# A change to a kernel

A Trainium2 kernel in raw Bass. Each change is traced through the code before it is run; then its result is given, and at the end why.

## The inputs

From the reference program:

~~~python
kernel_name = 'mk_perceiver_d1_seqx_r4_7b0d8c'
~~~

The reference program's inputs, by name, type and shape:

~~~text
x: float32 [32, 32, 256]
ctx_1024: float32 [32, 257, 256]
L0_xattn_Wq: float32 [1024, 256]
L0_xattn_bq: float32 [1024]
L0_xattn_Wk: float32 [1024, 256]
L0_xattn_bk: float32 [1024]
L0_xattn_Wv: float32 [1024, 256]
L0_xattn_bv: float32 [1024]
L0_xattn_Wo: float32 [256, 1024]
L0_xattn_bo: float32 [256]
L0_attn_Wq: float32 [256, 256]
L0_attn_Wk: float32 [256, 256]
L0_attn_Wv: float32 [256, 256]
L0_attn_Wo: float32 [256, 256]
L0_ffn_gate_w: float32 [8, 256]
L0_ffn_w_gate: float32 [8, 256, 352]
L0_ffn_w_up: float32 [8, 256, 352]
L0_ffn_w_down: float32 [8, 352, 256]
L0_ffn_sw_gate: float32 [256, 704]
L0_ffn_sw_up: float32 [256, 704]
L0_ffn_sw_down: float32 [704, 256]
~~~

## The kernel

This version passes the check below. Parts that the changes do not touch are left out, as marked.

~~~python
from contextlib import ExitStack
import numpy as np
import concourse.bass as bass
from concourse import mybir
F32 = mybir.dt.float32
F32R = mybir.dt.float32r
ALU = mybir.AluOpType
ACT = mybir.ActivationFunctionType
AX = mybir.AxisListType
P = 128
D = 256
KC = D // P
B, T = 32, 32
NK = 257
NKP = NK + 1
H, DK = 16, 64
HP = H // 2
LH, LD = 16, 16
LV = LD + 2
GB = 8
NG = B // GB
GR = GB * T
RT = GR // P
ROWS = B * T
TILES = ROWS // P
E, FE = 8, 352
SHARED_TILES = -(-2 * FE // P)
# ... lines 28 to 33 stand in the diff
LN_EPS = 1e-5
EPS = 1e-6
ROUTE_SCALE = 2.5
U_QP, U_ATT, U_O = 0, 16, 20
NU = 21
# ... lines 39 to 41 left out
NEXT = ("xn1", "qb")
LINEAR = ("xn2", "lq", "lk", "v", "sc0", "pv0", "sc1", "pv1", "ot", "y")
FULL = LINEAR + ("xn1", "qb", "xn3", "log", "ct")
LAST = LINEAR + ("xn3", "log", "ct")
WITH_HIGH = ("xn1", "xn2", "lq", "lk", "ot", "xn3")
TAIL = 2 * GB
# ... lines 48 to 55 stand in the diff
    def before(self, u):
        return self.base + self.units.index(u)
    def high(self, u):
        return self.base_high + self.highs.index(u) + 1
    def at(self, slot):
        return [u for u in self.units if SLOT[u] == slot]
def side_of(g):
    if isinstance(g, int):
        assert g == 0
# ... lines 65 to 71 stand in the diff
    def add(self, ins):
        ins.then_inc(self.sem, 1)
        self.n += 1
    def wait(self):
        self.eng.wait_ge(self.sem, self.base + self.n)
# ... lines 77 to 79 left out
def build(nc, a, out):
    ctx = ExitStack()
    with ctx:
        def sem(name):
            return ctx.enter_context(nc.semaphore(name))
        place = {"at": 16512}
        def at(offset, name, shape, dt):
            return nc.alloc_sbuf_tensor_at(name, shape, dt, offset=offset)
        def sb(name, shape, dt):
            offset = place["at"]
            place["at"] = (offset + int(np.prod(shape[1:])) * 4 + 31) // 32 * 32
            return at(offset, name, shape, dt)
        ident = sb("ident", [P, P], F32)
# ... lines 93 to 108 left out
        comb = sb("comb", [P, RT, E], F32)
        PHASE = place["at"]
        bqk = sb("bqk", [H, 1], F32)
        wqb_h = sb("wqb_h", [P, KC, H], F32R)
        wqb_l = sb("wqb_l", [P, KC, H], F32R)
# ... lines 114 to 123 left out
        xg = sb("xg", [P, RT, D], F32)
# ... lines 125 to 127 left out
        vaug = sb("vaug", [P, RT, LH, LV], F32)
# ... lines 129 to 132 left out
        SF = place["at"]
        fm = sb("fm", [P, 2, KC, GR], F32)
        combT = at(SF, "combT", [E, GR], F32)
        qb_sb = at(SF + 1024, "qb_sb", [H, GR], F32)
        SA = place["at"]
        x2s = at(SA, "x2s", [P, 2, KC, GR], F32R)
        am = at(SA, "am", [P, RT, LH, T], F32)
# ... lines 140 to 157 left out
        RA = place["at"]
# ... lines 159 to 167 left out
        RB = RA + 16384
# ... lines 169 to 178 left out
        cl_h = at(RB + 50176, "cl_h", [B, D], F32R)
        cl_l = at(RB + 51200, "cl_l", [B, D], F32R)
        bk_sb = at(RB + 52224, "bk_sb", [P, HP], F32)
        bkd = at(RB + 52288, "bkd", [P, HP, H], F32)
        wqb = at(RB + 52800, "wqb", [P, KC, H], F32)
# ... lines 184 to 206 stand in the diff
        ft_d = nc.dram_tensor("xt_scratch", [NG, P, 2, KC, GR], F32).ap()
        cb_d = nc.dram_tensor("comb_scratch", [E, FE // CB, ROWS], F32).ap()
        def bank3(i, n):
            return ps[:, i, :].rearrange("p (n c) -> p n c", n=n)
        def head(t, h):
            return t[:, :, :, T * h:T * h + T]
        def by_batch(ap):
            return ap.rearrange("p k (b q) -> p k b q", q=T)
        def diag(ap, j):
            flat = ap.rearrange("p a h -> p (a h)")
            return flat[:, j:j + (HP - 1) * (H + 2) + 1:H + 2]
        def groups(eng, body):
# ... lines 219 to 230 stand in the diff
        setup_pe = sem("setup_pe")
        setup_dve = sem("setup_dve")
        whi = sem("weight_high")
# ... lines 234 to 243 left out
        made = sem("unit_made")
        high = sem("unit_high")
        drained = sem("unit_drained")
        side_made = sem("side_unit_made")
        side_high = sem("side_unit_high")
        side_drained = sem("side_unit_drained")
# ... lines 250 to 273 left out
        logit_sub = sem("logits_less_max")
        logit_exp = sem("logits_exp")
        comb_ready = sem("comb_ready")
        x2_stored = sem("x2_stored")
        x3_stored = sem("xt_stored")
        cb_stored = sem("comb_stored")
        ft_ld = sem("ffn_xT_loaded")
        fx_ld = sem("ffn_x_loaded")
        comb_ld = [sem(f"comb_loaded{s}") for s in range(2)]
        fw_ld = [sem(f"ffn_weights_loaded{s}") for s in range(2)]
        fw_split = sem("ffn_weights_split")
        gu_made = sem("gate_up_made")
        silu_done = sem("silu_done")
        h_mid = sem("h_unweighted_done")
        h_done = sem("h_done")
        h_hi = sem("h_high")
        h_lo = sem("h_low")
        down_done = sem("down_done")
# ... lines 292 to 295 left out
        def f32(ap):
            return ap.bitcast(F32)
        N_CONST = 5
        NUNITS = 2 * FTILES
# ... lines 300 to 309 left out
        LN_LAST = 2 + 3 * (NG - 1)
        block = ctx.enter_context(nc.Block())
        @block.sync
        def _(sp):
# ... lines 314 to 318 left out
            sp.dma_start(xn[:], a["x"][0:GR, :].rearrange("(r p) d -> p r d", p=P)).then_inc(xn_ld, 16)
# ... lines 320 to 326 left out
            sp.dma_start(xg[:], a["x"][0:GR, :].rearrange("(r p) d -> p r d", p=P)).then_inc(xg_ld, 16)
            sp.wait_ge(wlo, 1)
            for j, src in enumerate((cl_h, cl_h, cl_l)):
                sp.dma_start(c3_d[:, j, :], f32(src[:])).then_inc(c3_stored, 16)
            sp.wait_ge(c3_stored, 48)
            with sp.Fori(0, NG) as g:
# ... lines 333 to 337 left out
                for b in range(GB + 1):
# ... lines 339 to 343 left out
                    if b > 0:
                        sp.wait_ge(cn_split, 2 * n)
                        sp.dma_start(cn_raw[:], a["ctx"][bass.ds(n - 1, 1), 0:2 * P, :].rearrange(
                            "o (k p) d -> p (o k) d", p=P)).then_inc(cn_ld, 16)
                        s = (b - 1) % 2
# ... lines 349 to 366 stand in the diff
                    r = j * 2 + s
                    t = r + SHARED_TILES
                    sp.wait_ge(fw_split, 2 * (t - 1))
                    sp.dma_start(fw_raw[s][:], a["ffn"][bass.ds(t, 1)].rearrange("o p w -> p (o w)")
                                 ).then_inc(fw_ld[s], 16)
                    sp.wait_ge(h_done, 2 * (t - 1))
                    for k in range(P // CB):
                        sp.dma_start(cw[s][CB * k:CB * (k + 1), :],
                                     cb_d.rearrange("e r t -> (e r) t")[bass.ds(r * (P // CB) + k, 1), :]
                                     .partition_broadcast(CB).rearrange("p o t -> p (o t)")
                                     ).then_inc(comb_ld[s], 16)
# ... lines 378 to 383 left out
        def _(pool):
            def round_high(dst, src):
                return nc.gpsimd.tensor_tensor(dst, src, zero[:, 0:1].broadcast_to(list(src.shape)), ALU.add)
# ... lines 387 to 390 left out
            st.link(nc.gpsimd.affine_select(out=ident[:], in_=ident[:], compare_op=ALU.not_equal, fill=1.0,
                                            base=0, pattern=[[-1, P]], channel_multiplier=1))
# ... lines 393 to 398 left out
            st.link(nc.gpsimd.affine_select(out=lower[:], in_=lower[:], compare_op=ALU.is_gt, fill=0.0,
                                            base=0, pattern=[[1, E], [-1, E]], channel_multiplier=0))
            for t in (wv_h, wv_l):
                nc.gpsimd.memset(f32(t[:, :, :, DK:2 * DK]), 0.0).then_inc(ct_split, 1)
            nc.gpsimd.memset(vaug[:, :, :, LD:LD + 1], 1.0).then_inc(cn_split, 2)
            nc.gpsimd.memset(vaug[:, :, :, LD + 1:LV], 0.0).then_inc(scores_made, 4)
            nc.gpsimd.memset(combT[:], 0.0).then_inc(u_made, 4)
            nc.gpsimd.memset(rsm[:], 0.0).then_inc(x2_stored, 16)
            nc.gpsimd.memset(rank[:], 0.0).then_inc(x3_stored, 16)
            nc.gpsimd.memset(comb[:], 0.0).then_inc(cb_stored, 16)
# ... lines 409 to 412 left out
            def head_queries(r, g, side):
                pool.wait_ge(f_sum, g + 1)
                if r:
                    pool.wait_ge(side_made, side.count("sc0"))
                nc.gpsimd.tensor_tensor(qx[1][:], fm[:, 0, 1, None, r * P:(r + 1) * P].broadcast_to([P, LH // KC, P]),
                                        of_head[:, :, None].broadcast_to([P, LH // KC, P]), ALU.mult
                                        ).then_inc(f_ready, 1)
            def split_ct(n):
# ... lines 421 to 423 left out
                round_high(flat[0], flat[2]).then_inc(ct_split, 1)
                pool.wait_ge(ct_split, 2 * n + 3)
                nc.gpsimd.tensor_tensor(flat[1], flat[2], f32(flat[0]), ALU.subtract).then_inc(ct_split, 1)
            def split_cn(n):
# ... lines 428 to 430 left out
                round_high(flat[0], flat[2]).then_inc(cn_split, 1)
                pool.wait_ge(cn_split, 2 * n + 3)
                nc.gpsimd.tensor_tensor(flat[1], flat[2], f32(flat[0]), ALU.subtract).then_inc(cn_split, 1)
            root(1)
            def group(g):
# ... lines 436 to 444 left out
                for b in range(GB):
# ... lines 446 to 450 left out
                    if b == 3 and full:
                        head_queries(1, g - 1, side)
                    if b == 5:
                        root(ln + 1)
                    if b == 6 and full:
                        root(ln + 2)
# ... lines 457 to 481 stand in the diff
                return nc.scalar.activation(dst, src, ACT.Identity)
            act.wait_ge(weight_ld[0], 32)
            copy(cl_h[:], cl_raw[:]).then_inc(whi, 1)
            act.wait_ge(const_ld, 16 * N_CONST)
            copy(gate_h[:], gateT[:]).then_inc(whi, 1)
            for i, (hi, raw) in enumerate((
# ... lines 488 to 492 left out
                copy(hi, raw).then_inc(whi, 1)
            act.wait_ge(setup_dve, 4)
            copy(wqb_h[:], wqb[:]).then_inc(whi, 1)
# ... lines 496 to 502 stand in the diff
                    act.wait_ge(side_drained, side.count(u))
                    act.dma_start(qb_d[bass.ds(g, 1)].rearrange("o h r -> (o h) r"), qb_sb[:]
                                  ).then_inc(qb_stored, 16)
                elif u == "xn2":
                    act.wait_ge(x3_stored, 16 * (g + 1))
                    copy(x2s[:, 0], src).then_inc(side_high, 1)
                elif u in ("lq", "lk"):
                    nc.scalar.activation(fa[:, int(u == "lk")], src, ACT.Abs).then_inc(side_high, 1)
# ... lines 511 to 516 left out
                elif u == "ot":
                    copy(ot_h[:], src).then_inc(side_high, 1)
                elif u == "y":
                    act.wait_ge(side_drained, side.count(u))
                    act.dma_start(x2_d[bass.ds(g * GR, GR), :].rearrange("(r p) d -> p r d", p=P), xg[:]
                                  ).then_inc(x2_stored, 16)
# ... lines 523 to 528 stand in the diff
                    act.wait_ge(logit_sub, g + 1)
                    nc.scalar.activation(rl[:], rl[:], ACT.Exp).then_inc(logit_exp, 1)
                elif u == "ct":
                    act.wait_ge(side_drained, side.count(u))
                    act.dma_start(cb_d[:, :, bass.ds(g * GR, GR)],
                                  combT[:, None, :].broadcast_to([E, FE // CB, GR])).then_inc(cb_stored, 16)
            side_unit(FIRST_SIDE, "xn1", 0)
            side_unit(FIRST_SIDE, "qb", 0)
            def group(g):
                side = side_of(g)
                def high_part(u, dst, src, bias=None):
                    act.wait_ge(made, g * NU + u + 1)
# ... lines 541 to 544 left out
                if len(side.units) > 2:
                    act.wait_ge(made, g * NU)
# ... lines 547 to 564 left out
                def slot(k):
                    for u in side.at(k):
                        side_unit(side, u, g + 1 if u in NEXT else g - 1)
                    if k == 9:
                        if len(side.units) > 2:
                            act.wait_ge(side_made, side.count("ot"))
                        act.dma_start(xn[:], a["x"][bass.ds((g + 1) * GR, GR), :].rearrange(
                            "(r p) d -> p r d", p=P)).then_inc(xn_ld, 16)
                    if k == 15 and len(side.units) > 2:
                        act.wait_ge(x2_stored, 16 * (g + 1))
# ... lines 575 to 582 left out
                for b in range(GB):
                    for k in range(2):
                        act.wait_ge(pt_made, g * (3 * GB) + 3 * b + k + 1)
                        copy(pt_h[:, k, :], ps[:, 4 + k, :]).then_inc(pt_hi, 1)
                    act.wait_ge(pt_made, g * (3 * GB) + 3 * b + 3)
                    copy(pl3[:], ps[0:3, UB, :]).then_inc(pt_hi, 1)
# ... lines 589 to 591 left out
                    for dt in range(KC):
                        act.wait_ge(u_made, g * (2 * GB) + 4 + 2 * b + dt + 1)
                        copy(qu_h[:, dt, b, :], ps[:, UB, :]).then_inc(u_hi, 1)
# ... lines 595 to 597 left out
                for i in range(4):
                    high_part(U_ATT + i, [at_h[:, 2 * i + k, :] for k in range(2)],
                              [bank3(ATT_BANK[i], 2)[:, k, :] for k in range(2)],
                              [bv_sb[:, 2 * i + k:2 * i + k + 1] for k in range(2)])
# ... lines 602 to 622 stand in the diff
        @block.vector
        def _(dve):
            V = nc.vector
# ... lines 626 to 634 left out
            def row_stats(steps, x):
                for r in range(RT):
                    steps.add(V.bn_stats(stats[:, r, :], x[:, r, :]))
                steps.wait()
                steps.add(V.memset(lnt[:, 3, :], 0.0))
                for r in range(RT):
                    steps.add(V.bn_aggr(mv[:, r, :], stats[:, r, :]))
                steps.wait()
                V.tensor_scalar(lnt[:, 0, :], mv[:, :, 1], LN_EPS, None, ALU.add).then_inc(ln_var, 1)
            def normalize_rows(steps, n, x):
                dve.wait_ge(ln_y, n)
                steps.link(V.tensor_tensor(lnt[:, 3, :], lnt[:, 2, :], lnt[:, 2, :], ALU.mult))
                steps.link(V.tensor_tensor(lnt[:, 3, :], lnt[:, 3, :], lnt[:, 0, :], ALU.mult))
                steps.link(V.tensor_scalar(lnt[:, 3, :], lnt[:, 3, :], -0.5, 1.5, ALU.mult, ALU.add))
                steps.link(V.tensor_tensor(lnt[:, 3, :], lnt[:, 2, :], lnt[:, 3, :], ALU.mult))
                for r in range(RT):
                    V.tensor_scalar(xn[:, r, :], x[:, r, :], mv[:, r, 0:1], lnt[:, 3, r:r + 1],
                                    ALU.subtract, ALU.mult).then_inc(xn_ready, 1)
            def features(g):
                dve.wait_ge(f_ln, g + 1)
                fl = [t[:].rearrange("p j k r -> p (j k r)") for t in (fm, fa)]
                V.scalar_tensor_tensor(fl[0], fl[0], EPS, fl[1], ALU.add, ALU.add).then_inc(f_sum, 1)
                dve.wait_ge(f_sum, g + 1)
            def head_queries(r):
                V.tensor_tensor(qx[0][:], fm[:, 0, 0, None, r * P:(r + 1) * P].broadcast_to([P, LH // KC, P]),
# ... lines 660 to 666 stand in the diff
                    dve.wait_ge(side_made, side.count(u))
                if u in ("xn1", "xn2", "xn3", "ot"):
# ... lines 669 to 675 stand in the diff
                        dve.wait_ge(cb_stored, 16 * (g + 1))
                        dve.wait_ge(qb_stored, 16 * (g + 2))
                    V.tensor_scalar(fm[:, int(u == "lk")], src, 0.0, None, ALU.max).then_inc(side_drained, 1)
                elif u == "v":
# ... lines 680 to 691 stand in the diff
                                    den[:, 1, r, :, None].broadcast_to([P, LH, LD]), ALU.mult
                                    ).then_inc(side_drained, 1)
                elif u == "y":
                    V.tensor_tensor(xg[:], src, xg[:], ALU.add).then_inc(side_drained, 1)
# ... lines 696 to 706 stand in the diff
                V.tensor_copy(rsm[:, 3, :], rsm[:, 0, :]).then_inc(logit_sub, 1)
            def route(steps, g):
                dve.wait_ge(logit_exp, g + 1)
                steps.link(V.tensor_reduce(rsm[:, 1, :], rl[:], AX.X, ALU.add))
                steps.link(V.reciprocal(rsm[:, 1, :], rsm[:, 1, :]))
                steps.link(V.tensor_tensor(rl[:], rl[:], wide(rsm[:, 1, :]), ALU.mult))
                of_e = rl[:, :, :, None].broadcast_to([P, RT, E, E])
                of_f = rl[:, :, None, :].broadcast_to([P, RT, E, E])
                steps.add(V.tensor_tensor(rgt[:], of_f, of_e, ALU.is_gt))
                steps.link(V.tensor_tensor(req[:], of_f, of_e, ALU.is_equal))
                steps.link(V.tensor_tensor(req[:], req[:], lower[:, None].broadcast_to([P, RT, E, E]), ALU.mult))
                steps.link(V.tensor_tensor(rgt[:], rgt[:], req[:], ALU.add))
                steps.link(V.tensor_reduce(rank[:], rgt[:], AX.X, ALU.add))
                steps.link(V.tensor_scalar(rank[:], rank[:], 1.5, None, ALU.is_lt))
                steps.link(V.tensor_tensor(rl[:], rl[:], rank[:], ALU.mult))
                steps.link(V.tensor_reduce(rsm[:, 2, :], rl[:], AX.X, ALU.add))
                steps.link(V.tensor_scalar(rsm[:, 2, :], rsm[:, 2, :], 1e-20, None, ALU.add))
                steps.link(V.reciprocal(rsm[:, 2, :], rsm[:, 2, :]))
                steps.link(V.tensor_scalar(rsm[:, 2, :], rsm[:, 2, :], ROUTE_SCALE, None, ALU.mult))
                V.tensor_tensor(comb[:], rl[:], wide(rsm[:, 2, :]), ALU.mult).then_inc(comb_ready, 1)
# ... lines 727 to 732 left out
            V.tensor_tensor(cl_l[:], cl_raw[:], f32(cl_h[:]), ALU.subtract).then_inc(wlo, 1)
            dve.wait_ge(whi, 2)
            V.tensor_tensor(gate_l[:], gateT[:], f32(gate_h[:]), ALU.subtract).then_inc(wlo, 1)
# ... lines 736 to 739 left out
            for i, (lo_, raw, hi) in enumerate((
# ... lines 741 to 746 left out
                V.tensor_tensor(lo_, raw, f32(hi), ALU.subtract).then_inc(wlo, 1)
            side_unit(first, FIRST_SIDE, "xn1", 0)
            side_unit(first, FIRST_SIDE, "qb", 0)
            def group(g):
# ... lines 751 to 757 left out
                def low_part(u, dst, src, hi, bias=None):
                    dve.wait_ge(high, g * N_HIGH + HIGH_OF[u])
                    for k in range(len(dst)):
                        if bias is None:
                            ins = V.tensor_tensor(dst[k], src[k], f32(hi[k]), ALU.subtract)
                        else:
                            ins = V.scalar_tensor_tensor(dst[k], src[k], bias[k], f32(hi[k]), ALU.add, ALU.subtract)
# ... lines 765 to 772 left out
                for i in range(QU):
                    dve.wait_ge(q_high, g * QU + i + 1)
                    for k in range(2):
                        hp = 2 * i + k
                        ins = V.scalar_tensor_tensor(q_l[:, hp, :], bank3(i, 2)[:, k, :], bq_sb[:, hp:hp + 1],
# ... lines 778 to 810 left out
                for b in range(GB):
# ... lines 812 to 827 left out
                    elif full:
                        dve.wait_ge(side_made, side.count("xn1"))
                        normalize_rows(steps, ln + 2, xg)
                    for dt in range(KC):
                        dve.wait_ge(u_hi, g * (2 * GB) + 2 * b + dt + 1)
                        V.tensor_tensor(qu_l[:, dt, b, :], ps[:, UB, :], f32(qu_h[:, dt, b, :]),
                                        ALU.subtract).then_inc(u_lo, 1)
# ... lines 835 to 851 left out
                dve.wait_ge(made, g * NU + U_O + 1)
                V.tensor_tensor(xg[:], bank3(O_BANK, RT), xg[:], ALU.add).then_inc(drained, 1)
                dve.wait_ge(drained, g * NU + U_O + 1)
                assert steps.n == (DVE_G if full else DVE_0), (full, steps.n)
            dve.wait_ge(c3_stored, 48)
            groups(dve, group)
# ... lines 858 to 899 stand in the diff
            dve.wait_ge(fx_ld, 16)
            for r in range(TILES):
                if r % 2 == 0:
                    dve.wait_ge(fy_made, r // 2 + 1)
                V.tensor_tensor(fy[:, r, :], ps[:, 4 + r // 2, (r % 2) * D:(r % 2 + 1) * D], fx[:, r, :],
                                ALU.add).then_inc(fy_ready, 1)
        @block.tensor
        def _(pe):
            mm = nc.tensor.matmul
            def mm3(dst, w, x, start, stop):
                mm(dst, w[0], x[0], start=start, stop=False)
                mm(dst, w[0], x[1], start=False, stop=False)
                return mm(dst, w[1], x[0], start=False, stop=stop)
# ... lines 913 to 935 left out
            def side_waits(side, u, g, ln):
                if u != side.units[0] or side is not FIRST_SIDE:
                    pe.wait_ge(side_drained, side.before(u))
                if u in ("xn1", "xn2", "xn3"):
                    pe.wait_ge(xn_ready, RT * ln)
                elif u in ("sc0", "sc1"):
                    pe.wait_ge(f_ready, 4 * g + 2 * int(u[2]) + 2)
# ... lines 943 to 955 stand in the diff
                elif u == "v":
                    for r in range(RT):
                        w = slice(r * P, (r + 1) * P)
                        for kc in range(KC):
                            ins = mm3(bank[:, r * D:(r + 1) * D], (x2s[:, 0, kc, w], x2s[:, 1, kc, w]),
                                      (lw_h[:, 2, kc, :], lw_l[:, 2, kc, :]), kc == 0, kc == 1)
                elif u in ("sc0", "sc1"):
                    r = int(u[2])
# ... lines 964 to 977 stand in the diff
                elif u == "y":
                    for r in range(RT):
                        w = slice(r * P, (r + 1) * P)
                        for kc in range(KC):
                            ins = mm3(bank[:, r * D:(r + 1) * D], (ot_h[:, kc, w], ot_l[:, kc, w]),
                                      (lw_h[:, 3, kc, :], lw_l[:, 3, kc, :]), kc == 0, kc == 1)
                elif u == "log":
                    for r in range(RT):
                        w = slice(r * P, (r + 1) * P)
                        for kc in range(KC):
                            ins = mm3(bank[:, r * E:(r + 1) * E], (x2s[:, 0, kc, w], x2s[:, 1, kc, w]),
# ... lines 989 to 995 stand in the diff
            pe.wait_ge(wlo, 9)
            pe.wait_ge(setup_dve, 5)
            side_waits(FIRST_SIDE, "qb", 0, 1)
            side_unit(FIRST_SIDE, "qb")
            pe.wait_ge(side_drained, 2)
# ... lines 1001 to 1011 left out
            def group(g):
# ... lines 1013 to 1025 left out
                for h in range(H):
                    if full and h == 1:
                        pe.wait_ge(drained, g * NU)
                    if full and h == 3:
                        pe.wait_ge(side_drained, side.base)
                    if h >= 4:
                        pe.wait_ge(drained, g * NU + U_QP + h - 3)
                    pe.wait_ge(q_drained, g * QU + h // 4 + 1)
                    rows = slice(DK * (h % 2), DK * (h % 2) + DK)
# ... lines 1035 to 1039 left out
                    ins.then_inc(made, 1)
# ... lines 1041 to 1077 left out
                for b in range(GB):
# ... lines 1079 to 1087 left out
                    for dt in range(KC):
                        units = side.at(2 * b + dt)
                        def waits():
                            for u in units:
                                side_waits(side, u, g + 1 if u in NEXT else g - 1, lns.get(u))
# ... lines 1093 to 1104 left out
                for i in range(4):
                    if i == 3:
                        pe.wait_ge(drained, g * NU + U_ATT + 1)
# ... lines 1108 to 1115 left out
                    ins.then_inc(made, 1)
# ... lines 1117 to 1120 left out
                pe.wait_ge(drained, g * NU + U_ATT + 4)
                for r in range(RT):
                    w = slice(r * P, (r + 1) * P)
                    for hp in range(HP):
                        ins = mm3(ps[:, O_BANK, r * D:(r + 1) * D], (at_h[:, hp, w], at_l[:, hp, w]),
                                  (wo_h[:, hp, :], wo_l[:, hp, :]), hp == 0, hp == HP - 1)
# ... lines 1127 to 1164 stand in the diff
                    ins = nc.tensor.transpose(ps[:, 4 + r // 2, (r % 2) * D + dt * P:(r % 2) * D + (dt + 1) * P],
                                              fo[:, dt, r * P:(r + 1) * P], ident[:])
                if r % 2:
                    ins.then_inc(fy_made, 1)
def kernel(**inputs):
# ... lines 1170 to 1179 left out
    def tiles(gate, up, down):
# ... lines 1181 to 1186 left out
        rows = _np.zeros((128 * n, 256), down.dtype)
# ... lines 1188 to 1221 left out
~~~

## The check

Each version is built for the chip and then run in the instruction-level simulator with its race detector on. The run must end, and the outputs must be finite and agree with the reference within bounds. A version can fail by a data race, a semaphore race, a deadlock, NaN or inf, wrong values, a read of memory that it has not written, or a refusal by the build. The simulator fills memory that was never written with NaN and refuses most reads of bytes that still belong to an earlier tile. The race detector takes semaphore waits and drains, with what follows from them, as order. Queue order serves between TensorE's matmuls and transposes, except in the row-tile case below; on another engine it does not order a compute instruction's write after an earlier compute instruction's read, whatever the distance. It also counts as data races, when nothing orders them, two engines on one PSUM bank and 32-partition quadrant, reads included; two matmuls from different row tiles of one tiling mode into one bank and quadrant; and two Pool instructions in which different Q7 cores both read or both write the same 16 partitions, the cores being counted from each operand's start partition. A wait on an engine's compute instruction covers its earlier compute instructions. Most reads of SBUF or PSUM bytes last written under another tensor's name are refused, padding included.

## Change 1, to the kernel above

~~~diff
--- before.py
+++ after.py
@@ -28,6 +28,7 @@
 ROUTED_TILES = E * FE // P
 FTILES = SHARED_TILES + ROUTED_TILES
 FW = 2 * KC * P + D
+EARLY = 5
 CB = 32
 HALF = 512
 SCALE = 1.0 / 8.0
@@ -48,8 +49,8 @@
 SLOT = {"xn2": 0, "lq": 1, "lk": 2, "v": 3, "sc0": 5, "pv0": 6, "sc1": 7, "pv1": 8, "ot": 9, "y": 10,
         "xn1": 12, "qb": 13, "xn3": 14, "log": 15, "ct": TAIL}
 class Side:
-    def __init__(self, units, base, base_high):
-        self.units, self.base, self.base_high = units, base, base_high
+    def __init__(self, units, base, base_high, bank=7):
+        self.units, self.base, self.base_high, self.bank = units, base, base_high, bank
         self.highs = [u for u in units if u in WITH_HIGH]
     def count(self, u):
         return self.base + self.units.index(u) + 1
@@ -65,7 +66,11 @@
         return Side(NEXT, len(NEXT), 1)
     return Side(FULL, (g - 1) * len(FULL) + 2 * len(NEXT), (g - 1) * 6 + 2)
 FIRST_SIDE = Side(NEXT, 0, 0)
-LAST_SIDE = Side(LAST, (NG - 1) * len(FULL) + 2 * len(NEXT), (NG - 1) * 6 + 2)
+LAST_SIDE = Side(LAST, (NG - 1) * len(FULL) + 2 * len(NEXT), (NG - 1) * 6 + 2, bank=1)
+def ffn_unit(u):
+    return (u % EARLY, u // EARLY) if u < 2 * EARLY else (u // 2, u % 2)
+def ffn_slot(t):
+    return t if t < EARLY else t % 2
 class Steps:
     def __init__(self, eng, sem, base=0):
         self.eng, self.sem, self.base, self.n = eng, sem, base, 0
@@ -184,23 +189,25 @@
         gateT = at(RB + 52928, "gateT", [P, KC, E], F32)
         assert END <= nc.sbuf_usable_end, (END, nc.sbuf_usable_end)
         place["at"] = RA
-        fts = sb("fts", [P, 2, KC, ROWS], F32R)
-        fw_raw = [sb(f"fw_raw{s}", [P, FW], F32) for s in range(2)]
-        fw_h = [sb(f"fw_h{s}", [P, FW], F32R) for s in range(2)]
-        fw_l = [sb(f"fw_l{s}", [P, FW], F32R) for s in range(2)]
-        cw = [sb(f"comb_rows{s}", [P, ROWS], F32) for s in range(2)]
-        assert place["at"] <= nc.sbuf_usable_end, place["at"]
-        place["at"] = PHASE
-        fx = sb("fx", [P, TILES, D], F32)
         sg = [sb(f"sg{s}", [P, HALF], F32) for s in range(2)]
         hm = [sb(f"hm{s}", [P, HALF], F32) for s in range(2)]
         hh = [sb(f"hh{s}", [P, HALF], F32R) for s in range(2)]
         hl = [sb(f"hl{s}", [P, HALF], F32R) for s in range(2)]
+        assert place["at"] <= RB, place["at"]
+        place["at"] = RB
+        fts = sb("fts", [P, 2, KC, ROWS], F32R)
+        fw_raw = [sb(f"fw_raw{s}", [P, FW], F32) for s in range(2)]
+        cw = [sb(f"comb_rows{s}", [P, ROWS], F32) for s in range(2)]
+        fw_h = [sb(f"fw_h{s}", [P, FW], F32R) for s in range(EARLY)]
+        fw_l = [sb(f"fw_l{s}", [P, FW], F32R) for s in range(EARLY)]
+        assert place["at"] <= nc.sbuf_usable_end, place["at"]
+        place["at"] = PHASE
+        fx = sb("fx", [P, TILES, D], F32)
         fo = sb("fo", [P, KC, ROWS], F32)
         fy = sb("fy", [P, TILES, D], F32)
         assert place["at"] <= SA, place["at"]
         ps = ctx.enter_context(nc.psum_tensor("ps", [P, 8, 512], F32))
-        UB, SIDE = 6, 7
+        UB = 6
         c3_d = nc.dram_tensor("c3_scratch", [B, 3, D], F32).ap()
         qb_d = nc.dram_tensor("qb_scratch", [NG + 1, H, GR], F32).ap()
         x2_d = nc.dram_tensor("x2_scratch", [ROWS, D], F32).ap()
@@ -219,12 +226,11 @@
             body(0)
             with eng.Fori(1, NG) as g:
                 body(g)
-        def for_tiles(eng, tile):
-            for t in range(SHARED_TILES):
-                tile(t, t % 2)
+        def for_routed(eng, unit):
             with eng.Fori(0, ROUTED_TILES // 2) as j:
                 for s in range(2):
-                    tile(j * 2 + SHARED_TILES + s, s)
+                    for half in range(2):
+                        unit(j * 4 + 2 * SHARED_TILES + 2 * s + half, half, half, s, j)
         const_ld = sem("const_loaded")
         weight_ld = [sem(f"weight_loaded{i}") for i in range(6)]
         mask_ready = sem("mask_ready")
@@ -349,18 +355,18 @@
                         sp.wait_ge(u_made, 2 * n)
                         sp.dma_start(f32(c3[s][:]), c3_d[bass.ds(n - 1, 1)].rearrange("o j d -> (o j) d")
                                      ).then_inc(c3_ld[s], 16)
-            sp.wait_ge(drained, NG * NU)
+            sp.wait_ge(made, (NG - 1) * NU + U_O)
             for t in range(2):
                 sp.dma_start(fw_raw[t][:], a["ffn"][t]).then_inc(fw_ld[t], 16)
-            for g in range(NG):
+            for g in range(NG - 1):
                 sp.wait_ge(x3_stored, 16 * (g + 2))
                 for k in range(2):
                     sp.dma_start(f32(fts[:, k, :, g * GR:(g + 1) * GR]), ft_d[g, :, k]).then_inc(ft_ld, 16)
-            sp.wait_ge(x2_stored, 16 * (NG + 1))
-            sp.dma_start(fx[:], x2_d.rearrange("(r p) d -> p r d", p=P)).then_inc(fx_ld, 16)
             for t in range(2, SHARED_TILES):
                 sp.wait_ge(fw_split, 2 * (t - 1))
                 sp.dma_start(fw_raw[t % 2][:], a["ffn"][t]).then_inc(fw_ld[t % 2], 16)
+            sp.wait_ge(x2_stored, 16 * (NG + 1))
+            sp.dma_start(fx[:], x2_d.rearrange("(r p) d -> p r d", p=P)).then_inc(fx_ld, 16)
             sp.wait_ge(cb_stored, 16 * (NG + 1))
             with sp.Fori(0, ROUTED_TILES // 2) as j:
                 for s in range(2):
@@ -457,25 +463,28 @@
                     if b + 1 < GB:
                         split_cn(n + 1)
             groups(pool, group)
+            def split(t, s, raw, turn):
+                pool.wait_ge(fw_ld[raw], 16 * turn)
+                if not isinstance(t, int):
+                    pool.wait_ge(down_done, 2 * (t - 1))
+                round_high(fw_h[s][:], fw_raw[raw][:]).then_inc(fw_split, 1)
+                pool.wait_ge(fw_split, 2 * t + 1)
+                nc.gpsimd.tensor_tensor(fw_l[s][:], fw_raw[raw][:], f32(fw_h[s][:]), ALU.subtract
+                                        ).then_inc(fw_split, 1)
+            split(0, 0, 0, 1)
             root(LN_LAST + 1)
-            def split(t, s, turn):
-                pool.wait_ge(fw_ld[s], 16 * turn)
-                if not isinstance(t, int) or t >= 2:
-                    pool.wait_ge(down_done, 2 * (t - 1))
-                round_high(fw_h[s][:], fw_raw[s][:]).then_inc(fw_split, 1)
-                pool.wait_ge(fw_split, 2 * t + 1)
-                nc.gpsimd.tensor_tensor(fw_l[s][:], fw_raw[s][:], f32(fw_h[s][:]), ALU.subtract
-                                        ).then_inc(fw_split, 1)
+            split(1, 1, 1, 1)
+            split(2, 2, 0, 2)
             head_queries(0, NG - 1, LAST_SIDE)
             head_queries(1, NG - 1, LAST_SIDE)
-            split(0, 0, 1)
+            split(3, 3, 1, 2)
+            split(4, 4, 0, 3)
             root(LN_LAST + 2)
-            split(1, 1, 1)
-            for t in range(2, SHARED_TILES):
-                split(t, t % 2, t // 2 + 1)
+            pool.wait_ge(down_done, EARLY + 2)
+            split(5, ffn_slot(5), 1, 3)
             with pool.Fori(0, ROUTED_TILES // 2) as j:
                 for s in range(2):
-                    split(j * 2 + SHARED_TILES + s, s, j + SHARED_TILES // 2 + 1)
+                    split(j * 2 + SHARED_TILES + s, s, s, j + SHARED_TILES // 2 + 1)
         @block.scalar
         def _(act):
             def copy(dst, src):
@@ -496,7 +505,7 @@
             def side_unit(side, u, g):
                 if u in WITH_HIGH:
                     act.wait_ge(side_made, side.count(u))
-                src = bank3(SIDE, KC)
+                src = bank3(side.bank, KC)
                 if u == "xn1":
                     copy(x1_h[:], src).then_inc(side_high, 1)
                 elif u == "qb":
@@ -523,6 +532,9 @@
                 elif u == "xn3":
                     copy(x2s[:, 0], src).then_inc(side_high, 1)
                     act.wait_ge(side_drained, side.count(u))
+                    if side is LAST_SIDE:
+                        act.dma_start(f32(fts[:, :, :, (NG - 1) * GR:]), f32(x2s[:])).then_inc(ft_ld, 16)
+                        return
                     act.dma_start(ft_d[bass.ds(g, 1)].rearrange("o p k c r -> p (o k c) r"),
                                   f32(x2s[:].rearrange("p k c r -> p (k c) r"))).then_inc(x3_stored, 16)
                 elif u == "log":
@@ -602,21 +614,47 @@
                 slot(TAIL)
             act.wait_ge(c3_stored, 48)
             groups(act, group)
-            for u in LAST:
+            def last_side(u):
                 side_unit(LAST_SIDE, u, NG - 1)
-            def unit(i, half):
+            def silu(i, p):
                 act.wait_ge(gu_made, 2 * i + 1)
                 if not isinstance(i, int) or i >= 2:
                     act.wait_ge(h_done, i - 1)
-                nc.scalar.activation(sg[half][:], ps[:, 4 + 2 * half, :], ACT.Silu).then_inc(silu_done, 1)
+                nc.scalar.activation(sg[p][:], ps[:, 4 + 2 * p, :], ACT.Silu).then_inc(silu_done, 1)
+            def hidden_high(i, p):
                 act.wait_ge(h_done, i + 1)
                 if not isinstance(i, int) or i >= 2:
                     act.wait_ge(down_done, i - 1)
-                copy(hh[half][:], hm[half][:]).then_inc(h_hi, 1)
-            def ffn_tile(t, s):
-                for half in range(2):
-                    unit(2 * t + half, half)
-            for_tiles(act, ffn_tile)
+                copy(hh[p][:], hm[p][:]).then_inc(h_hi, 1)
+            act.wait_ge(made, NG * NU)
+            silu(0, 0)
+            last_side("xn2")
+            hidden_high(0, 0)
+            silu(1, 1)
+            hidden_high(1, 1)
+            last_side("lq")
+            last_side("lk")
+            last_side("v")
+            silu(2, 0)
+            hidden_high(2, 0)
+            silu(3, 1)
+            last_side("ot")
+            hidden_high(3, 1)
+            last_side("y")
+            silu(4, 0)
+            last_side("xn3")
+            hidden_high(4, 0)
+            last_side("log")
+            silu(5, 1)
+            hidden_high(5, 1)
+            last_side("ct")
+            for u in range(6, 2 * SHARED_TILES):
+                silu(u, u % 2)
+                hidden_high(u, u % 2)
+            def unit(i, half, p, s, j):
+                silu(i, p)
+                hidden_high(i, p)
+            for_routed(act, unit)
             act.wait_ge(down_done, NUNITS)
             for r in (0, 2):
                 copy(fo[:, r // 2, 0:HALF], ps[:, r, :]).then_inc(fo_ready, 1)
@@ -660,7 +698,7 @@
                                 of_head[:, :, None].broadcast_to([P, LH // KC, P]), ALU.mult
                                 ).then_inc(f_ready, 1)
             def side_unit(steps, side, u, g):
-                src = bank3(SIDE, KC)
+                src = bank3(side.bank, KC)
                 if u in WITH_HIGH:
                     dve.wait_ge(side_high, side.high(u))
                 else:
@@ -669,7 +707,7 @@
                     hi, lo = {"xn1": (x1_h[:], x1_l[:]), "ot": (ot_h[:], ot_l[:])}.get(u, (x2s[:, 0], x2s[:, 1]))
                     V.tensor_tensor(lo, src, f32(hi), ALU.subtract).then_inc(side_drained, 1)
                 elif u == "qb":
-                    V.tensor_scalar(qb_sb[:], ps[0:H, SIDE, 0:GR], bqk[:, 0:1], None, ALU.add
+                    V.tensor_scalar(qb_sb[:], ps[0:H, side.bank, 0:GR], bqk[:, 0:1], None, ALU.add
                                     ).then_inc(side_drained, 1)
                 elif u in ("lq", "lk"):
                     if u == "lq":
@@ -680,12 +718,12 @@
                     V.tensor_copy(vaug[:, :, :, 0:LD], src.rearrange("p r (h e) -> p r h e", e=LD)
                                   ).then_inc(side_drained, 1)
                 elif u in ("sc0", "sc1"):
-                    V.tensor_tensor(am[:, int(u[2])], ps[:, SIDE, :].rearrange("p (h t) -> p h t", t=T),
+                    V.tensor_tensor(am[:, int(u[2])], ps[:, side.bank, :].rearrange("p (h t) -> p h t", t=T),
                                     causal[:, None, :].broadcast_to([P, LH, T]), ALU.mult
                                     ).then_inc(side_drained, 1)
                 elif u in ("pv0", "pv1"):
                     r = int(u[2])
-                    nd = ps[:, SIDE, 0:LH * LV].rearrange("p (h e) -> p h e", e=LV)
+                    nd = ps[:, side.bank, 0:LH * LV].rearrange("p (h e) -> p h e", e=LV)
                     steps.link(V.tensor_scalar(den[:, 0, r, :], nd[:, :, LD], EPS, None, ALU.add))
                     steps.link(V.reciprocal(den[:, 1, r, :], den[:, 0, r, :]))
                     V.tensor_tensor(xn[:, r, :].rearrange("p (h e) -> p h e", e=LD), nd[:, :, 0:LD],
@@ -696,11 +734,11 @@
                 elif u == "log":
                     logits(steps, side)
                 elif u == "ct":
-                    V.tensor_copy(combT[:], ps[0:E, SIDE, 0:GR]).then_inc(side_drained, 1)
+                    V.tensor_copy(combT[:], ps[0:E, side.bank, 0:GR]).then_inc(side_drained, 1)
             def wide(ap):
                 return ap[:, :, None].broadcast_to([P, RT, E])
             def logits(steps, side):
-                lg = ps[:, SIDE, 0:RT * E].rearrange("p (t e) -> p t e", e=E)
+                lg = ps[:, side.bank, 0:RT * E].rearrange("p (t e) -> p t e", e=E)
                 steps.link(V.tensor_reduce(rsm[:, 0, :], lg, AX.X, ALU.max))
                 V.tensor_tensor(rl[:], lg, wide(rsm[:, 0, :]), ALU.subtract).then_inc(side_drained, 1)
                 dve.wait_ge(side_drained, side.count("log"))
@@ -858,42 +896,64 @@
             last = Steps(dve, dve_steps, DVE_FIRST + DVE_0 + (NG - 1) * DVE_G)
             row_stats(last, xg)
             normalize_rows(last, LN_LAST + 1, xg)
-            for u in LAST:
+            def last_side(u):
                 side_unit(last, LAST_SIDE, u, NG - 1)
-                if u == "v":
-                    features(NG - 1)
-                    head_queries(0)
-                if u == "pv0":
-                    head_queries(1)
-                if u == "log":
-                    route(last, NG - 1)
-                if u == "y":
-                    dve.wait_ge(side_drained, LAST_SIDE.count("y"))
-                    row_stats(last, xg)
-                    normalize_rows(last, LN_LAST + 2, xg)
-            def unit(i, half, s, routed):
+            def hidden(i, p, comb_row=None):
                 dve.wait_ge(gu_made, 2 * i + 2)
                 dve.wait_ge(silu_done, i + 1)
                 if not isinstance(i, int) or i >= 2:
                     dve.wait_ge(h_hi, i - 1)
-                up = ps[:, 5 + 2 * half, :]
-                if not routed:
-                    V.tensor_tensor(hm[half][:], up, sg[half][:], ALU.mult).then_inc(h_done, 1)
+                up = ps[:, 5 + 2 * p, :]
+                if comb_row is None:
+                    V.tensor_tensor(hm[p][:], up, sg[p][:], ALU.mult).then_inc(h_done, 1)
                 else:
-                    V.tensor_tensor(sg[half][:], up, sg[half][:], ALU.mult).then_inc(h_mid, 1)
+                    V.tensor_tensor(sg[p][:], up, sg[p][:], ALU.mult).then_inc(h_mid, 1)
                     dve.wait_ge(h_mid, i - 2 * SHARED_TILES + 1)
-                    V.tensor_tensor(hm[half][:], sg[half][:], cw[s][:, half * HALF:(half + 1) * HALF], ALU.mult
-                                    ).then_inc(h_done, 1)
+                    V.tensor_tensor(hm[p][:], sg[p][:], comb_row, ALU.mult).then_inc(h_done, 1)
+            def hidden_low(i, p):
                 dve.wait_ge(h_hi, i + 1)
-                V.tensor_tensor(hl[half][:], hm[half][:], f32(hh[half][:]), ALU.subtract).then_inc(h_lo, 1)
-            def ffn_tile(t, s):
-                routed = not isinstance(t, int)
-                if routed:
-                    turn = (t - SHARED_TILES - s) * 32 + 64
-                    dve.wait_ge(comb_ld[s], turn)
-                for half in range(2):
-                    unit(t * 2 + half, half, s, routed)
-            for_tiles(dve, ffn_tile)
+                V.tensor_tensor(hl[p][:], hm[p][:], f32(hh[p][:]), ALU.subtract).then_inc(h_lo, 1)
+            hidden(0, 0)
+            last_side("xn2")
+            hidden_low(0, 0)
+            hidden(1, 1)
+            hidden_low(1, 1)
+            last_side("lq")
+            last_side("lk")
+            last_side("v")
+            features(NG - 1)
+            head_queries(0)
+            hidden(2, 0)
+            hidden_low(2, 0)
+            last_side("sc0")
+            head_queries(1)
+            last_side("pv0")
+            last_side("sc1")
+            last_side("pv1")
+            hidden(3, 1)
+            last_side("ot")
+            hidden_low(3, 1)
+            last_side("y")
+            dve.wait_ge(side_drained, LAST_SIDE.count("y"))
+            row_stats(last, xg)
+            normalize_rows(last, LN_LAST + 2, xg)
+            hidden(4, 0)
+            last_side("xn3")
+            hidden_low(4, 0)
+            last_side("log")
+            route(last, NG - 1)
+            hidden(5, 1)
+            hidden_low(5, 1)
+            last_side("ct")
+            for u in range(6, 2 * SHARED_TILES):
+                hidden(u, u % 2)
+                hidden_low(u, u % 2)
+            def unit(i, half, p, s, j):
+                if half == 0:
+                    dve.wait_ge(comb_ld[s], (P // CB) * 16 * (j + 1))
+                hidden(i, p, cw[s][:, half * HALF:(half + 1) * HALF])
+                hidden_low(i, p)
+            for_routed(dve, unit)
             dve.wait_ge(down_done, NUNITS)
             for r in (1, 3):
                 V.tensor_copy(fo[:, r // 2, HALF:ROWS], ps[:, r, :]).then_inc(fo_ready, 1)
@@ -943,13 +1003,13 @@
                 elif u == "ct":
                     pe.wait_ge(comb_ready, g + 1)
             def side_unit(side, u):
-                bank = ps[:, SIDE, :]
+                bank = ps[:, side.bank, :]
                 if u in ("xn1", "xn2", "xn3"):
                     ins = transposes(bank)
                 elif u == "qb":
                     for kc in range(KC):
                         x = [t[:, kc, :].rearrange("p (b q) -> p q b", q=T) for t in (x1_h, x1_l)]
-                        ins = mm3(ps[0:H, SIDE, 0:GR], (wqb_h[:, kc, :], wqb_l[:, kc, :]), x, kc == 0, kc == 1)
+                        ins = mm3(ps[0:H, side.bank, 0:GR], (wqb_h[:, kc, :], wqb_l[:, kc, :]), x, kc == 0, kc == 1)
                 elif u in ("lq", "lk"):
                     for et in range(KC):
                         ins = projection(bank[:, et * GR:(et + 1) * GR], int(u == "lk"), et)
@@ -964,14 +1024,14 @@
                     for et in range(KC):
                         for b4 in range(4):
                             w = slice(r * P + T * b4, r * P + T * b4 + T)
-                            ins = mm(ps[T * b4:T * b4 + T, SIDE, et * GR:(et + 1) * GR], fm[:, 1, et, w],
+                            ins = mm(ps[T * b4:T * b4 + T, side.bank, et * GR:(et + 1) * GR], fm[:, 1, et, w],
                                      qx[et][:, :, T * b4:T * b4 + T], start=True, stop=True)
                 elif u in ("pv0", "pv1"):
                     r = int(u[2])
                     for b4 in range(4):
                         rows = slice(T * b4, T * b4 + T)
                         for h in range(LH):
-                            ins = mm(ps[rows, SIDE, h * LV:(h + 1) * LV], am[rows, r, h, :], vaug[rows, r, h, :],
+                            ins = mm(ps[rows, side.bank, h * LV:(h + 1) * LV], am[rows, r, h, :], vaug[rows, r, h, :],
                                      start=True, stop=True)
                 elif u == "ot":
                     ins = transposes(bank)
@@ -989,7 +1049,7 @@
                                       (gate_h[:, kc, :], gate_l[:, kc, :]), kc == 0, kc == 1)
                 elif u == "ct":
                     for r in range(RT):
-                        ins = nc.tensor.transpose(ps[0:E, SIDE, r * P:(r + 1) * P], comb[:, r, :], ident[:])
+                        ins = nc.tensor.transpose(ps[0:E, side.bank, r * P:(r + 1) * P], comb[:, r, :], ident[:])
                 ins.then_inc(side_made, 1)
             side_waits(FIRST_SIDE, "xn1", 0, 1)
             side_unit(FIRST_SIDE, "xn1")
@@ -1127,38 +1187,79 @@
                 ins.then_inc(made, 1)
                 queries(3)
             groups(pe, group)
-            for u in LAST:
+            def last_side(u):
                 side_waits(LAST_SIDE, u, NG - 1, {"xn2": LN_LAST + 1, "xn3": LN_LAST + 2}.get(u))
                 side_unit(LAST_SIDE, u)
-            pe.wait_ge(side_drained, LAST_SIDE.base + len(LAST))
-            pe.wait_ge(ft_ld, 32 * NG)
-            def down(i, half, s, start=False, stop=False):
+            def gate_up(i, half, p, s):
+                if not isinstance(i, int) or i >= 2:
+                    pe.wait_ge(h_lo, i - 1)
+                tok = slice(half * HALF, (half + 1) * HALF)
+                for gu in range(2):
+                    if isinstance(i, int) and i == 0 and gu == 1:
+                        pe.wait_ge(drained, NG * NU)
+                    for kc in range(KC):
+                        w = slice((gu * KC + kc) * P, (gu * KC + kc + 1) * P)
+                        ins = mm3(ps[:, 4 + 2 * p + gu, :], (fw_h[s][:, w], fw_l[s][:, w]),
+                                  (fts[:, 0, kc, tok], fts[:, 1, kc, tok]), kc == 0, kc == 1)
+                    ins.then_inc(gu_made, 1)
+            def down(i, half, p, s, start=False, stop=False):
                 pe.wait_ge(h_lo, i + 1)
                 for dt in range(KC):
                     w = slice(2 * KC * P + dt * P, 2 * KC * P + (dt + 1) * P)
                     ps_ = ps[:, 2 * dt + half, :]
-                    mm(ps_, fw_h[s][:, w], hh[half][:], start=start, stop=False, skip_group_check=True)
-                    mm(ps_, fw_h[s][:, w], hl[half][:], start=False, stop=False, skip_group_check=True)
-                    ins = mm(ps_, fw_l[s][:, w], hh[half][:], start=False, stop=stop, skip_group_check=True)
+                    mm(ps_, fw_h[s][:, w], hh[p][:], start=start, stop=False, skip_group_check=True)
+                    mm(ps_, fw_h[s][:, w], hl[p][:], start=False, stop=False, skip_group_check=True)
+                    ins = mm(ps_, fw_l[s][:, w], hh[p][:], start=False, stop=stop, skip_group_check=True)
                 ins.then_inc(down_done, 1)
-            def unit(i, half, s):
-                if not isinstance(i, int) or i >= 2:
-                    pe.wait_ge(h_lo, i - 1)
-                for gu in range(2):
-                    for kc in range(KC):
-                        w = slice((gu * KC + kc) * P, (gu * KC + kc + 1) * P)
-                        tok = slice(half * HALF, (half + 1) * HALF)
-                        ins = mm3(ps[:, 4 + 2 * half + gu, :], (fw_h[s][:, w], fw_l[s][:, w]),
-                                  (fts[:, 0, kc, tok], fts[:, 1, kc, tok]), kc == 0, kc == 1)
-                    ins.then_inc(gu_made, 1)
-                if not isinstance(i, int) or i >= 1:
-                    down(i - 1, 1 - half, s if half else 1 - s, start=isinstance(i, int) and i <= 2)
-            def ffn_tile(t, s):
+            def first_gate_up(u):
+                t, half = ffn_unit(u)
                 pe.wait_ge(fw_split, 2 * t + 2)
-                for half in range(2):
-                    unit(t * 2 + half, half, s)
-            for_tiles(pe, ffn_tile)
-            down(NUNITS - 1, 1, (FTILES - 1) % 2, stop=True)
+                gate_up(u, half, u % 2, ffn_slot(t))
+            def first_down(u):
+                t, half = ffn_unit(u)
+                down(u, half, u % 2, ffn_slot(t), start=t == 0)
+            pe.wait_ge(ft_ld, 64)
+            first_gate_up(0)
+            last_side("xn2")
+            first_gate_up(1)
+            first_down(0)
+            last_side("lq")
+            last_side("lk")
+            first_down(1)
+            last_side("v")
+            first_gate_up(2)
+            last_side("sc0")
+            first_down(2)
+            last_side("pv0")
+            last_side("sc1")
+            last_side("pv1")
+            first_gate_up(3)
+            last_side("ot")
+            first_down(3)
+            last_side("y")
+            first_gate_up(4)
+            last_side("xn3")
+            first_down(4)
+            last_side("log")
+            pe.wait_ge(ft_ld, 32 * (NG - 1) + 16)
+            first_gate_up(5)
+            first_gate_up(6)
+            last_side("ct")
+            pe.wait_ge(side_drained, LAST_SIDE.base + len(LAST))
+            first_down(5)
+            for u in range(7, 2 * SHARED_TILES):
+                first_gate_up(u)
+                first_down(u - 1)
+            def unit(i, half, p, s, j):
+                if half == 0:
+                    pe.wait_ge(fw_split, i + 2)
+                gate_up(i, half, p, s)
+                if half:
+                    down(i - 1, 0, 0, s)
+                else:
+                    down(i - 1, 1, 1, 1 - s)
+            for_routed(pe, unit)
+            down(NUNITS - 1, 1, 1, (FTILES - 1) % 2, stop=True)
             pe.wait_ge(fo_ready, 4)
             for r in range(TILES):
                 for dt in range(KC):
~~~

### Trace

1. The hunks in order.
- Constants and `Side`: `EARLY = 5`, a bank per side (`LAST_SIDE` bank 1), `ffn_unit`, `ffn_slot`.
- SBUF: `sg/hm/hh/hl` move to RA; `fts`, `fw_raw`, `cw` and five `fw_h/fw_l` go to RB; `fx/fo/fy` stay at PHASE.
- `for_routed` replaces `for_tiles`.
- SP: starts on `made`, loads three groups of `fts`, and loads `fx` later.
- Pool: splits use five slots.
- ACT: interleaves last side and FFN; xn3 is written straight into `fts`, on `ft_ld`.
- DVE: the same interleaving.
- PE: the same, with a partial wait `ft_ld` 64, then 112.

2. Sizes. NG=4, GR=256, ROWS=1024, SHARED_TILES=6, ROUTED_TILES=22, FTILES=28, NUNITS=56, FW=768. RA gets 8 × 2048 = 16384 bytes, exactly RB-RA, so `assert place["at"] <= RB` holds. RB gets 16384 + 6144 + 8192 + 30720 = 61440 bytes. The total cannot be formed, because the base of RA is left out.

3. Unit mapping. Units 0..4 are tiles 0..4 half 0; 5..9 are tiles 0..4 half 1; 10 and 11 are tile 5. Each (tile, half) appears once. Routed i = 4j+12+2s+half has parity `half`, matching p. The last call is unit 55, half 1, slot 27%2=1. This is consistent.

4. Does a weight slot get overwritten early? `split(5, ffn_slot(5), 1, 3)` writes slot 1, held by tile 1, whose units are 1 and 6. `down_done` EARLY+2=7 covers down 6. Tile 6 (slot 0) waits 10, while tile 0 is finished after down 5, count 6. Tile 7 waits 12, covering tile 5's units 10 and 11. Tile 8 waits 14, covering 12 and 13. Closed.

5. `fw_raw` turns. Tile t≥2 loads after `fw_split` 2(t-1), which is the second increment of tile t-2. Turns are 1,1,2,2,3,3, then j+4. Each `fw_ld[s]` has only one load outstanding, so those waits are exact.

6. PSUM. `down` uses banks half and 2+half. Units 0..4 use banks 0 and 2, while the last side uses bank 1. Unit 5 starts banks 1 and 3 after `pe.wait_ge(side_drained, LAST_SIDE.base + len(LAST))`. `start=t == 0` is true for units 0 and 5, one per half. Gate/up uses banks 4..7; bank 7's old side is drained before `first_gate_up(1)`, because xn2's side wait comes first. Gate/up 0 waits `drained` 84 only before bank 5; the value of O_BANK is left out.

7. Could the interleaving deadlock? For unit 3, PE issues gate 3, ot, down 3; ACT does silu 3, ot, high 3; DVE does hidden 3, ot, low 3. For unit 5, PE issues gates 5 and 6 (needing `h_lo` 4 and 5, both available after unit 4), then ct. DVE runs route, unit 5, ct; ACT runs log, unit 5, ct. Pool's `split(5, ...)` waits down 7, which needs only earlier tiles. SP's `x2_stored` 80 comes from ACT's y, which needs units up to 3. No cycle appears.

8. `head_queries(1)` on DVE now comes after sc0. It rewrites `qx[0]`, and DVE's sc0 has already waited `side_made`, so PE's read is over. Closed by that wait.

9. The `fts` loads. SP, for g=0,1,2, waits `x3_stored` 32, 48, 64, then issues two DMAs with `.then_inc(ft_ld, 16)`. SP gets there only after `made` 83, which is late in group 3. Group 2's xn3 is in slot 14 of that same group, before the attention units, so all three waits can be met together. Six DMAs are then in flight, with 96 increments among them. PE runs `pe.wait_ge(ft_ld, 64)` and immediately reads `fts[:, :, kc, 0:512]`, groups 0 and 1.

10. Does anything make 64 mean the first four DMAs? SP waits nothing on `ft_ld` between issues. The `x3_stored` waits order each source, not the previous load's landing. The Trainium skill's DMA page states that a queue's DMAs do not complete in FIFO order, that two DMAs sharing a semaphore can meet a wait before the earlier one has landed, and that each in-flight slot should have its own semaphore. Two loads of group 2 plus two of the earlier ones also give 64. The wait can thus be met by different increments, and group 1's columns may be unwritten or still in flight. Nothing on PE holds back group 2's DMAs until after this wait.

11. The later wait, 32*3+16=112, equals all six SP loads plus ACT's one DMA, so it is unambiguous. ACT's DMA follows `side_made` for xn3, which PE issues after the first wait, so it cannot feed the 64. The old code waited for 32*NG, the whole count. The defect is the partial wait alone.

12. Weighing. Slots, banks and queue orders hold where printed. The overlay of RB on live group operands and the space total rest on unprinted lines. The fault that stands is the `ft_ld` 64 wait with 96 increments outstanding on every schedule where `x3_stored` is already 64. A semaphore race is forecast first, with a data race on `fts` as its consequence.

Verdict before the run: it fails with a semaphore race (chance of passing: 23 in 100).

### Result

The version failed with a semaphore race.

~~~text
SemaphoreRace: PE (I-5756) waits for semaphore $158 ffn_xT_loaded >= 64, which can be met by SP (I-415) (incremented it to 16), SP (I-416) (incremented it to 32), SP (I-418) (incremented it to 48), SP (I-419) (incremented it to 64) and also by SP (I-418) (incremented it to 48), SP (I-419) (incremented it to 64), SP (I-421) (incremented it to 80), SP (I-422) (incremented it to 96): on hardware the wait may pass after either.
~~~

## Trying a fix

Steps 9 and 10 found it. I-415, I-416, I-418 and I-419 are the loads of groups 0 and 1; I-421 and I-422 are group 2's. A repair can order group 2's increments after the first 64, and SP is where they are issued.

~~~diff
--- before.py
+++ after.py
@@ -361,4 +361,6 @@
             for g in range(NG - 1):
                 sp.wait_ge(x3_stored, 16 * (g + 2))
+                if g == 2:
+                    sp.wait_ge(ft_ld, 64)
                 for k in range(2):
                     sp.dma_start(f32(fts[:, k, :, g * GR:(g + 1) * GR]), ft_d[g, :, k]).then_inc(ft_ld, 16)
~~~

Only four DMAs can feed `ft_ld` when SP waits for 64, so group 2's increments follow the counted ones. ACT's increment follows PE's own wait, and 112 stays the full total. SP waits only on its own loads, so no cycle arises. The remaining risk is a second fault in the overlay of RB on late group operands, or in bank 4, which left-out lines decide. Chance of passing: 77 in 100.

The patched version passed the check.

The run confirms that the semaphore race is gone and that no second fault stops the simulator; the patched version was not run on a chip. The patch cures the fault: when `ft_ld` reaches 64, the four loads of groups 0 and 1 have landed. It gives up the overlap of group 2's loads, and of the SP loads issued after them, with those four. PE's early start stays. By the same rule a semaphore of its own for group 2's loads, with PE's later waits split to match, would keep that overlap.

## Why change 1 failed

The deciding rule is the check's: on a DMA semaphore, an increment that a wait does not count is safe only when it is ordered after the wait, or after the increments that the wait counted. Group 2's increments were ordered after neither. The ground for it is the page that step 10 names, and by that page PE on a chip could read columns not yet landed (not run). Before the change PE waited for the full total, 32 × 4 = 128, which the loads reach only when all eight have landed.

The trace in hindsight. The forecast was right, and steps 9 and 10 decided it. The message's named alternative leaves out both loads of group 0, where step 10 stressed group 1. Both fit the same partial wait.

Steps 2 and 6 left the space total and the value of `O_BANK` open because lines are not printed. The patched version touches neither, so its pass shows that the space suffices and that the simulator finds no fault from the value of `O_BANK`. It also bears out steps 4 and 7 there on slots and deadlock, but says nothing about the chip. The data race on `fts` that was forecast as a consequence was not reported in either run.

To carry over. When a full-count wait on a DMA semaphore becomes a partial one so that compute starts early, check that every increment which the wait does not count is ordered after the wait, or after the increments that it counts. If one is ordered after neither, the value does not say which loads landed. In the patched version group 2's loads may be in flight before PE's wait passes, and that is safe because they follow the counted increments.
